# A change to a kernel

A Trainium2 kernel in Tile for eight cores. Each change is traced through the code before it is run; then its result is given, and at the end why.

## The inputs

From the reference program:

~~~python
kernel_name = 'mk_decoder_postln_d1_seqx_r8_0e14db'
~~~

The reference program's inputs, by name, type and shape, before any split over the cores:

~~~text
x: bfloat16 [32, 56, 128]
ctx_1024: bfloat16 [32, 1500, 128]
L0_attn_w_attn: bfloat16 [128, 384]
L0_attn_b_attn: bfloat16 [384]
L0_attn_w_proj: bfloat16 [128, 128]
L0_attn_b_proj: bfloat16 [128]
L0_xattn_wq: bfloat16 [128, 128]
L0_xattn_wk: bfloat16 [128, 128]
L0_xattn_wv: bfloat16 [128, 128]
L0_xattn_wo: bfloat16 [128, 128]
L0_xattn_rel_bias: bfloat16 [32, 16]
L0_ffn_w1_w: bfloat16 [512, 128]
L0_ffn_w1_s: bfloat16 [512]
L0_ffn_w2_w: bfloat16 [512, 128]
L0_ffn_w2_s: bfloat16 [512]
L0_ffn_h1_w: bfloat16 [512, 512]
L0_ffn_h1_s: bfloat16 [512]
L0_ffn_h2_w: bfloat16 [512, 512]
L0_ffn_h2_s: bfloat16 [512]
L0_ffn_w3_w: bfloat16 [128, 512]
L0_ffn_w3_s: bfloat16 [128]
~~~

## The kernel

This version passes the check below.

~~~python
import ml_dtypes
import numpy as np
import concourse.bass as bass
from concourse import mybir
BF = mybir.dt.bfloat16
F32 = mybir.dt.float32
I32 = mybir.dt.int32
ET = mybir.EngineType
ACTF = mybir.ActivationFunctionType
ALU = mybir.AluOpType
AX = mybir.AxisListType
NB, T, D, S, H = 4, 56, 128, 1500, 16
NT, P = 12, 125
EPS = 1e-5
CORES = ("core_a", "core_b", "hbm")
def input_shard_spec():
    spec = {
        "x": (CORES, None, None),
        "ctx_1024": (CORES, None, None),
    }
    for n in ("w1", "w2", "h1", "h2", "w3"):
        spec[f"L0_ffn_{n}_w"] = (CORES, None)
        spec[f"L0_ffn_{n}_s"] = (CORES,)
    return spec
def _bucket(rp):
    b = 16 if rp > 0 else 0
    a = abs(rp)
    if a < 8:
        return b + a
    return b + 7 + sum(a >= lim for lim in (8, 12, 16, 23, 32, 46, 64, 91))
def _consts():
    c = np.zeros((128, 138), np.float32)
    for p in range(128):
        c[p, (p % 64) // 8] = 1.0
        c[p, 8 + (p // 8) % 2] = 1.0
    for k in range(56):
        c[56 + k, 10 + k] = 1.0
    o = np.zeros((32, 305), np.float32)
    for k in range(305):
        o[_bucket(k - 55), k] = 1.0
    return c.astype(ml_dtypes.bfloat16), o.astype(ml_dtypes.bfloat16)
def _toep(td, j):
    a = td[:, :]
    return bass.AP(tensor=a.tensor, offset=a.offset + P * j, ap=[[1, P], [305, 16], [1, 56]])
def kernel(tc, ins, outs):
    nc = tc.nc
    c1, c2 = _consts()
    cblob = nc.inline_tensor(c1, name="kconsts")
    oblob = nc.inline_tensor(c2, name="konehot")
    with (
        tc.sbuf_pool(name="cst", bufs=1) as cp,
        tc.sbuf_pool(name="wk", bufs=3) as wp,
        tc.manual_schedule(engines={ET.PE, ET.Activation, ET.DVE, ET.Pool}),
    ):
        _body(tc, ins, outs, cp, wp, cblob, oblob)
def _body(tc, ins, outs, cp, wp, cblob, oblob):
    nc = tc.nc
    pe, act, dve, pool, sp = nc.tensor, nc.scalar, nc.vector, nc.gpsimd, nc.sync
    x, ctx = ins["x"], ins["ctx_1024"]
    out = outs[0]
    def sb(shape, name, dt=BF):
        return cp.tile(shape, dt, name=name)
    def load(eng, shape, src, name, dt=BF):
        t = cp.tile(shape, dt, name=name)
        eng.dma_start(out=t[:], in_=src)
        return t
    act.preload_act_table_set("exp_and_others")
    identt = sb([128, 128], "identt")
    pool.memset(identt[:], 0.0)
    pool.affine_select(
        out=identt[:], in_=identt[:], compare_op=ALU.not_equal, fill=1.0, base=0,
        pattern=[[-1, 128]], channel_multiplier=1,
    )
    mask = sb([112, 112], "mask")
    pool.memset(mask[:], 0.0)
    pool.affine_select(
        out=mask[:], in_=mask[:], compare_op=ALU.is_ge, fill=-1e12, base=0,
        pattern=[[-1, 112]], channel_multiplier=1,
    )
    pool.affine_select(
        out=mask[:, 0:56], in_=mask[:, 0:56], compare_op=ALU.is_ge, fill=-1e12, base=55,
        pattern=[[0, 56]], channel_multiplier=-1,
    )
    mhalf = sb([128, 1], "mhalf", F32)
    pool.memset(mhalf[:], -0.5)
    xn = load(sp, [112, 2, 128], x[:, :, :].rearrange("(j i) t c -> (i t) j c", j=2), "xn")
    wat = load(act, [128, 384], ins["L0_attn_w_attn"][:, :], "wat")
    bcol = load(sp, [128, 3], ins["L0_attn_b_attn"][:].rearrange("(k p) -> p k", p=128), "bcol")
    rel = sb([32, 2, 16], "rel")
    rtab = ins["L0_xattn_rel_bias"]
    wpj = load(act, [128, 128], ins["L0_attn_w_proj"][:, :], "wpj")
    cst = load(act, [128, 138], cblob[:, :], "cst")
    bprj = load(pool, [1, 128], ins["L0_attn_b_proj"][:].unsqueeze(0), "bprj")
    pool.dma_start(out=rel[:, 0, :], in_=rtab[:, :])
    pool.dma_start(out=rel[:, 1, :], in_=rtab[31:32, :].to_broadcast([32, 16]))
    ident = identt[:]
    id112 = identt[0:112, 0:112]
    m8 = cst[:, 0:8]
    mpar = cst[:, 8:10]
    upper = cst[0:112, 10:138]
    ctxn = [sb([P, NT, 128], f"ctxn{b}") for b in range(NB)]
    ctxT = [sb([128, NT * P + 4], f"ctxT{b}") for b in range(NB)]
    kT = [sb([128, NT * P + 4], f"kT{b}") for b in range(NB)]
    vaug = [sb([128, NT, 8, 17], f"vaug{b}") for b in range(NB)]
    qbd = [sb([128, 8, 56], f"qbd{b}") for b in range(NB)]
    def load_ctx(b):
        sp.dma_start(out=ctxn[b][:, 0:2, :], in_=ctx[b, 0:250, :].rearrange("(j p) c -> p j c", p=P))
        sp.dma_start(out=ctxn[b][:, 2:12, :], in_=ctx[b, 250:1500, :].rearrange("(p j) c -> p j c", p=P))
    relx = sb([32, 16], "relx")
    tabr = sb([16, 305], "tabr")
    load_ctx(0)
    wkx = load(sp, [128, 128], ins["L0_xattn_wk"][:, :], "wkx")
    wqx = load(sp, [128, 128], ins["L0_xattn_wq"][:, :], "wqx")
    load_ctx(1)
    wvx = load(sp, [128, 128], ins["L0_xattn_wv"][:, :], "wvx")
    oneh = load(act, [32, 305], oblob[:, :], "oneh")
    w1n = load(sp, [64, 128], ins["L0_ffn_w1_w"][:, :], "w1n")
    w2n = load(sp, [64, 128], ins["L0_ffn_w2_w"][:, :], "w2n")
    h1n = load(sp, [64, 512], ins["L0_ffn_h1_w"][:, :], "h1n")
    h2n = load(sp, [64, 512], ins["L0_ffn_h2_w"][:, :], "h2n")
    w3n = load(sp, [16, 512], ins["L0_ffn_w3_w"][:, :], "w3n")
    load_ctx(2)
    won = load(sp, [128, 128], ins["L0_xattn_wo"][:, :], "won")
    load_ctx(3)
    scl = sb([64, 5], "scl")
    for b in range(NB):
        pool.memset(ctxT[b][:, NT * P :], 0.0)
        pool.memset(kT[b][:, NT * P :], 0.0)
    for k, wn in enumerate(("w1", "w2", "h1", "h2", "w3")):
        n = 16 if wn == "w3" else 64
        pool.dma_start(out=scl[0:n, k : k + 1], in_=ins[f"L0_ffn_{wn}_s"][:].unsqueeze(1))
    warm = sb([128, 512], "warm")
    dve.memset(warm[:], 0.0)
    ones1 = sb([1, 112], "ones1")
    dve.memset(ones1[:], 1.0)
    pool.tensor_tensor(rel[:, 0, :], rel[:, 0, :], rel[:, 1, :], ALU.subtract)
    NW = 30
    wts = [sb([P, H, 64], f"wt{i}") for i in range(NW)]
    for b in range(2):
        pool.memset(vaug[b][:, :, :, 16:17], 1.0)
    def wt(shape, name, dt=F32):
        return wp.tile(shape, dt, name=name, tag=name)
    def rsqrt(var, n, y=None):
        v = wt([112, 1], "rv")[0:n]
        y = y if y is not None else wt([112, 1], "ry")[0:n]
        pool.tensor_scalar(v, var, EPS, 1.0, ALU.add, ALU.mult)
        pool.tensor_tensor(y, v, mhalf[0:n, :], ALU.pow)
        return y
    def rsqrt_steps(var, n):
        v, y, a = [wt([112, 1], "c" + c)[0:n] for c in "vya"]
        c0, c1, c2 = 1.93118686, -1.36474145, 0.43356232
        k = float(np.sqrt(c2))
        steps = [
            lambda: dve.tensor_scalar(v, var, EPS, None, ALU.add),
            lambda: dve.tensor_scalar(y.bitcast(I32), v.bitcast(I32), -0.5, float(0x5F313F5F), ALU.mult, ALU.add),
            lambda: dve.tensor_tensor(a, y, y, ALU.mult),
            lambda: dve.scalar_tensor_tensor(a, a, k, v, ALU.mult, ALU.mult),
            lambda: dve.scalar_tensor_tensor(a, a, c1 / k, a, ALU.add, ALU.mult),
            lambda: dve.scalar_tensor_tensor(y, a, c0, y, ALU.add, ALU.mult),
        ]
        return y, steps
    def stats(src, n):
        st, mv = wt([112, 6], "st"), wt([112, 2], "mv")
        dve.bn_stats(st[0:n], src)
        dve.bn_aggr(mv[0:n], st[0:n])
        return mv
    wmp = tc.psum_pool(name="wm", bufs=1)
    chp = tc.psum_pool(name="ch", bufs=4)
    flp = tc.psum_pool(name="fl", bufs=3)
    wm_pool, ch_pool, fl_pool = wmp.__enter__(), chp.__enter__(), flp.__enter__()
    def ch(shape, dt=F32):
        return ch_pool.tile(shape, dt, name="ch", tag="ch")
    def fl(shape, dt=F32):
        return fl_pool.tile(shape, dt, name="fl", tag="fl")
    x1 = sb([112, 2, 128], "x1")
    x1T = sb([128, 2, 112], "x1T")
    xT = sb([128, 2, 112], "xT")
    rsd = 1.0 / float(np.sqrt(np.float32(128)))
    xb = sb([112, 2, 128], "xb", F32)
    vp = sb([112, 2, 128], "vp")
    wvp = sb([128, 128], "wvp")
    wvT = sb([128, 128], "wvT")
    bvb = sb([128, 112], "bvb")
    eb = sb([P, 2, H, 56], "eb")
    qTs = [sb([128, 112], f"qTs{j}") for j in range(2)]
    kTs = [sb([128, 112], f"kTs{j}") for j in range(2)]
    def x_transpose(j):
        tp = ch([128, 112], BF)
        pe.transpose(tp[:], xn[:, j, :], id112)
        dve.tensor_copy(xT[:, j, :], tp[:])
    def attn_qk(j, mk, on_act):
        if on_act:
            ps = [mk([128, 112])[:] for _ in range(2)]
        else:
            p2 = mk([128, 2, 112])
            ps = [p2[:, 0, :], p2[:, 1, :]]
        for k in range(2):
            pe.matmul(ps[k], lhsT=wat[:, k * 128 : k * 128 + 128], rhs=xT[:, j, :], start=True, stop=True)
        dve.tensor_scalar(qTs[j][:], ps[0], bcf[:, 0:1], rsd, ALU.add, ALU.mult)
        if on_act:
            act.activation(kTs[j][:], ps[1], ACTF.Identity, bias=bcf[:, 1:2])
        else:
            dve.tensor_scalar(kTs[j][:], ps[1], bcf[:, 1:2], None, ALU.add)
    nm = [sb([112, 1], f"nm{j}", F32) for j in range(2)]
    sm = [sb([112, 1], f"sm{j}", F32) for j in range(2)]
    rs = [sb([112, 1], f"rs{j}", F32) for j in range(2)]
    pex = [sb([112, 112], f"pex{j}") for j in range(2)]
    yv = [sb([112, 128], f"yv{j}", F32) for j in range(2)]
    def attn_soft(j, mk):
        sps = mk([112, 112])
        pe.matmul(sps[:], lhsT=id112, rhs=mask[:], start=True, stop=False)
        pe.matmul(sps[:], lhsT=qTs[j][:], rhs=kTs[j][:], start=False, stop=True)
        dve.tensor_reduce(nm[j][:], sps[:], AX.X, ALU.max, negate=True)
        return sps
    def attn_exp(j, sps):
        act.activation(pex[j][:], sps[:], ACTF.Exp, bias=nm[j][:], accum_out=sm[j][:])
    def attn_pT(j, mk):
        tp = mk([112, 112], BF)
        pe.transpose(tp[:], pex[j][:], id112)
        dve.reciprocal(rs[j][:], sm[j][:])
        pT = sb([112, 112], f"pT{j}")
        dve.tensor_copy(pT[:], tp[:])
        return pT
    def attn_av_mm(j, mk, pT):
        ps = mk([112, 128])
        pe.matmul(ps[:], lhsT=pT[:], rhs=vp[:, j, :], start=True, stop=True)
        return ps
    def attn_av_dve(j, ps):
        dve.scalar_tensor_tensor(yv[j][:], ps[:], rs[j][:], xb[:, j, :], ALU.mult, ALU.add)
        return stats(yv[j][:], 112)
    def attn_x1_dve(j, mv, r):
        dve.tensor_scalar(x1[:, j, :], yv[j][:], mv[:, 0:1], r, ALU.subtract, ALU.mult)
    def attn_x1_tr(j, mk):
        tp = mk([128, 112], BF)
        pe.transpose(tp[:], x1[:, j, :], id112)
        dve.tensor_copy(x1T[:, j, :], tp[:])
    def ctx_tr(mk, b, r, e, n=4):
        tp = mk([128, 8, 128], BF)
        for i in range(n):
            pe.transpose(tp[:, i, 0:P], ctxn[b][:, r * 4 + i, :], ident[0:P, 0:P])
        e(ctxT[b][:, r * 4 * P : (r * 4 + n) * P].rearrange("p (i s) -> p i s", s=P), tp[:, 0:n, 0:P])
    def k_proj(mk, b, r, e):
        ps = mk([128, 512])
        pe.matmul(ps[:, 0:500], lhsT=wkx[:], rhs=ctxT[b][:, r * 500 : r * 500 + 500], start=True, stop=True)
        e(kT[b][:, r * 500 : r * 500 + 500], ps[:, 0:500])
    def v_proj(mk, b, r):
        ps = mk([128, 4, 128])
        for i in range(4):
            o = (r * 4 + i) * P
            pe.matmul(ps[:, i, :], lhsT=ctxT[b][:, o : o + 128], rhs=wvx[:], start=True, stop=True)
        dve.tensor_copy(vaug[b][:, r * 4 : r * 4 + 4, :, 0:16], ps[:].rearrange("p i (w e) -> p i w e", e=16))
    def q_proj(mk, b):
        ps = mk([128, 56])
        pe.matmul(ps[:], lhsT=G[:], rhs=dg[:, b * 56 : b * 56 + 56], start=True, stop=True)
        q_mask(b, ps[:])
    def q_mask(b, q):
        dve.tensor_tensor(
            qbd[b][:],
            q.unsqueeze(1).to_broadcast([128, 8, 56]),
            m8.unsqueeze(2).to_broadcast([128, 8, 56]),
            ALU.mult,
        )
    wps = wm_pool.tile([128, 512], F32, name="wps", tag="wps")
    def warmup(n, w=128):
        for _ in range(n):
            pe.matmul(wps[:, 0:w], lhsT=warm[:, 0:128], rhs=warm[:, 0:w], start=True, stop=True)
    bcf = sb([128, 3], "bcf", F32)
    id32 = sb([112, 112], "id32", F32)
    cen = sb([128, 128], "cen")
    wqc = sb([128, 128], "wqc")
    G = sb([112, 128], "G", F32)
    dg = sb([112, 112], "dg", F32)
    yT = sb([128, 112], "yT")
    dve.tensor_scalar(cen[:], ident, 1.0 / 128.0, None, ALU.subtract)
    dve.tensor_copy(id32[:], id112)
    warmup(4, 512)
    x_transpose(0)
    dve.tensor_copy(bcf[:], bcol[:])
    warmup(4)
    x_transpose(1)
    attn_qk(0, ch, True)
    dve.tensor_copy(bvb[:], bcol[:, 2:3].to_broadcast([128, 112]))
    tp = fl([128, 128], BF)
    pe.transpose(tp[:], wat[:, 256:384], ident)
    act.copy(wvT[:], tp[:])
    warmup(2)
    sps = attn_soft(0, ch)
    ps = fl([128, 128])
    pe.matmul(ps[:], lhsT=wvT[:], rhs=wpj[:], start=True, stop=True)
    act.copy(wvp[:], ps[:])
    attn_exp(0, sps)
    warmup(3)
    ps = fl([112, 2, 128])
    for j in range(2):
        pe.matmul(ps[:, j, :], lhsT=xT[:, j, :], rhs=wvp[:], start=True, stop=True)
    dve.tensor_copy(vp[:, 0, :], ps[:, 0, :])
    xp = ch([112, 2, 128])
    def xbias(j):
        pe.matmul(xp[:, j, :], lhsT=id112, rhs=xn[:, j, :], start=True, stop=False)
        pe.matmul(xp[:, j, :], lhsT=bvb[:], rhs=wpj[:], start=False, stop=False)
        pe.matmul(xp[:, j, :], lhsT=ones1[:], rhs=bprj[:], start=False, stop=True)
    xbias(0)
    act.copy(xb[:, 0, :], xp[:, 0, :])
    pT = attn_pT(0, ch)
    act.copy(vp[:, 1, :], ps[:, 1, :])
    ctx_tr(fl, 0, 0, dve.tensor_copy)
    ps_av = attn_av_mm(0, ch, pT)
    ps = ch([128, 128])
    pe.matmul(ps[:], lhsT=cen[:], rhs=wqx[:], start=True, stop=True)
    act.copy(wqc[:], ps[:])
    xbias(1)
    act.copy(xb[:, 1, :], xp[:, 1, :])
    ctx_tr(fl, 0, 1, act.copy)
    dve.scalar_tensor_tensor(yv[0][:], ps_av[:], rs[0][:], xb[:, 0, :], ALU.mult, ALU.add)
    tp = ch([128, 112])
    pe.transpose(tp[:], yv[0][:], id32[:])
    ctx_tr(fl, 0, 2, act.copy)
    mv = stats(yv[0][:], 112)
    r = rsqrt(mv[:, 1:2], 112)
    dve.tensor_copy(yT[:], tp[:])
    k_proj(fl, 0, 0, act.copy)
    gp = ch([112, 128])
    pe.matmul(gp[:], lhsT=yT[:], rhs=wqc[:], start=True, stop=True)
    dve.tensor_copy(G[:], gp[:])
    k_proj(fl, 0, 1, act.copy)
    dve.tensor_scalar(dg[:], id32[:], r, None, ALU.mult)
    ctx_tr(fl, 1, 0, dve.tensor_copy)
    q_proj(ch, 0)
    k_proj(fl, 0, 2, dve.tensor_copy)
    act.activation(relx[:], rel[:, 0, :], ACTF.Exp)
    ctx_tr(fl, 1, 2, act.copy)
    ctx_tr(fl, 1, 1, dve.tensor_copy)
    x1late = lambda: attn_x1_dve(0, mv, r)
    for b in range(2, 4):
        pool.memset(vaug[b][:, :, :, 16:17], 1.0)
    for i in range(NW):
        pool.memset(wts[i][:, :, 56:64], 1.0)
    sclf = sb([64, 5], "sclf", F32)
    pool.tensor_copy(sclf[:, 0:4], scl[:, 0:4])
    pool.tensor_copy(sclf[0:16, 4:5], scl[0:16, 4:5])
    for k, w in enumerate((w1n, w2n, h1n, h2n, w3n)):
        n = 16 if k == 4 else 64
        pool.tensor_scalar(w[:], w[:], sclf[0:n, k : k + 1], 1.0, ALU.mult, ALU.mult)
    wom = sb([128, 2, 128], "wom")
    mparf = sb([128, 2], "mparf", F32)
    pool.tensor_copy(mparf[:], mpar)
    for par in range(2):
        pool.tensor_scalar(wom[:, par, :], won[:], mparf[:, par : par + 1], 1.0, ALU.mult, ALU.mult)
    flp.__exit__(None, None, None)
    chp.__exit__(None, None, None)
    wmp.__exit__(None, None, None)
    mspm = tc.psum_pool(name="ms", bufs=2, reuse_waits="tile")
    scpm = tc.psum_pool(name="sc", bufs=3, reuse_waits="tile")
    msp, scp = mspm.__enter__(), scpm.__enter__()
    def ms(shape, dt=F32):
        return msp.tile(shape, dt, name="ms", tag="ms")
    wmine = sb([128, 704], "wmine")
    wall = sb([128, 11, 8, 64], "wall")
    def ffn_weights():
        tp = ms([128, 704], BF)
        pe.transpose(tp[:, 0:64], w1n[:], ident[0:64, 0:64])
        pe.transpose(tp[:, 64:128], w2n[:], ident[0:64, 0:64])
        for q, w in enumerate((h1n, h2n)):
            for k in range(4):
                o = 128 + q * 256 + k * 64
                pe.transpose(tp[:, o : o + 64], w[:, k * 128 : k * 128 + 128], ident[0:64, 0:64])
        for k in range(4):
            o = 640 + k * 16
            pe.transpose(tp[:, o : o + 16], w3n[:, k * 128 : k * 128 + 128], ident[0:16, 0:16])
        dve.tensor_copy(wmine[:], tp[:])
        with tc.collective(replica_groups=[list(range(8))], shared_outs=[wall[:]], sems=1) as cc:
            cc.remote_dma_broadcast_einops(
                wall[:],
                wmine[:].rearrange("p (k f) -> p k f", f=64),
                remote_sem=cc.sems[0],
                repeat="R p k f -> S p k R f",
            )
            cc.wait_inc(cc.sems[0], 16, acquire=[wall[:]])
    def W12(k, m):
        return wall[:, k, 2 * m : 2 * m + 2, :].rearrange("p r f -> p (r f)")
    def HW(q, k, m):
        return wall[:, 2 + q * 4 + k, 2 * m : 2 * m + 2, :].rearrange("p r f -> p (r f)")
    def W3(k):
        return wall[:, 10, :, k * 16 : k * 16 + 16]
    aTp = sb([128, 304], "aT")
    pool.memset(aTp[:], 0.0)
    aT = aTp[:, 0:224].rearrange("p (u q t) -> p u q t", u=2, q=2)
    aTu = sb([128, 2, 2, 56], "aTu")
    x2U = [sb([112, 128], "x2U0"), sb([128, 128], "x2U1"), sb([128, 128], "x2U2")]
    for u in (1, 2):
        pool.memset(x2U[u][:], 0.0)
    x2T = [sb([128, 112], "x2T0"), sb([128, 56], "x2T1"), sb([128, 56], "x2T2")]
    chk = sb([128, 48], "chk", F32)
    recs = chk[:, 16:48].rearrange("p (b k) -> p b k", k=8)
    pool.memset(chk[:, 0:16], 1.0)
    pool.tensor_copy(chk[0:32, 0:16], relx[:])
    rng = sb([128, 48], "rng", F32)
    out_rng = sb([128, 48], "out_rng")
    def range_check(a, c):
        pool.tensor_scalar(rng[:, a:c], chk[:, a:c], 1e-30, 1e10, ALU.max, ALU.min)
        pool.tensor_tensor(out_rng[:, a:c], rng[:, a:c], chk[:, a:c], ALU.subtract)
    pvt = {}
    def fin_norm(b):
        o = pvt.pop(b)
        an = sb([128, 8, 16], f"an{b}")
        dve.reciprocal(recs[:, b, :], o[:, :, 16])
        dve.tensor_tensor(an[:], o[:, :, 0:16], recs[:, b, :].unsqueeze(2).to_broadcast([128, 8, 16]), ALU.mult)
        return an
    def fin_tr(b, mk, an):
        tp = mk([128, 2, 64], BF)
        pe.transpose(tp[:].rearrange("p q t -> p (q t)"), an[:].rearrange("p w d -> p (w d)"), ident)
        dst = aTu[:, :, b, :] if b < 2 else aT[:, b - 2, :, :]
        dve.tensor_copy(dst, tp[:, :, 0:56])
    def finish(b, mk):
        fin_tr(b, mk, fin_norm(b))
    def unit_mm(u, mk):
        y2 = unit_x1(u, mk)
        unit_av(u, y2)
        return y2
    def unit_x1(u, mk):
        y2 = mk([112 if u == 0 else 128, 128])
        lhsT = (id112, ident[0:112, :], upper)[u]
        pe.matmul(y2[:], lhsT=lhsT, rhs=x1[:, 0 if u == 0 else 1, :], start=True, stop=False)
        return y2
    def unit_av(u, y2):
        for par in range(2):
            o = (u - 1) * 112 + par * 56
            lhsT = aTu[:, par].rearrange("p b t -> p (b t)") if u == 0 else aTp[:, o : o + 128]
            pe.matmul(y2[:], lhsT=lhsT, rhs=wom[:, par, :], start=False, stop=(par == 1))
    def unit_tr(u, mk):
        n = 112 if u == 0 else 56
        tp = mk([128, n], BF)
        pe.transpose(tp[:], x2U[u][0:n], ident[0:n, 0:n])
        dve.tensor_copy(x2T[u][:], tp[:])
    ustate = {}
    def unit_a(u):
        n = 112 if u == 0 else 56
        y2 = unit_mm(u, ms)
        y2s = sb([n, 128], f"y2s{u}", F32)
        dve.tensor_copy(y2s[:], y2[0:n])
        mv = stats(y2s[:], n)
        ustate[u] = (y2s, mv, rsqrt(mv[0:n, 1:2], n))
    def unit_x(u):
        n = 112 if u == 0 else 56
        y2s, mv, r = ustate[u]
        dve.tensor_scalar(x2U[u][0:n], y2s[:], mv[0:n, 0:1], r, ALU.subtract, ALU.mult)
    hA1 = sb([128, 4, 112], "hA1")
    def early_w12(p):
        ps = ms([128, 2, 2, 112])
        for k in range(2):
            for m in range(2):
                pe.matmul(ps[:, k, m, :], lhsT=W12(k, 2 * p + m), rhs=x2T[0][:], start=True, stop=True)
        e = wt([128, 2, 112], "e")
        act.activation(e[:], ps[:, 0], ACTF.Tanh, scale=0.5)
        def a():
            dve.scalar_tensor_tensor(e[:], e[:], 1.0, ps[:, 0], ALU.add, ALU.mult)
        def b():
            dve.scalar_tensor_tensor(hA1[:, 2 * p : 2 * p + 2, :], e[:], 0.5, ps[:, 1], ALU.mult, ALU.mult)
        return a, b
    def scores(g, keep):
        b, i = divmod(g, NT)
        ps = scp.tile([128, 2, 512], F32, name="sc", tag="sc")
        for _ in range(keep):
            pe.matmul(ps[:, 0, 0:448], lhsT=ident, rhs=ctxT[0][:, 0:448], start=True, stop=True)
        for q in range(2):
            pe.matmul(
                ps[:, q, 0:448],
                lhsT=kT[b][64 * q : 64 * q + 64, i * P : i * P + 128],
                rhs=qbd[b][64 * q : 64 * q + 64].rearrange("p h t -> p (h t)"),
                start=True,
                stop=True,
            )
        act.activation(
            wts[g % NW][:, :, 0:56].rearrange("p (q h) t -> p q h t", q=2),
            ps[0:P, :, 0:448].rearrange("p q (h t) -> p q h t", t=56),
            ACTF.Exp,
        )
    def ebm(b, i):
        w = wts[(b * NT + i) % NW]
        pool.tensor_tensor(w[:, :, 0:56], w[:, :, 0:56], eb[:, i, :, ::-1], ALU.mult)
    def pv(g):
        b, i = divmod(g, NT)
        if i == 2:
            pvt[b] = ms([128, 8, 17])
        w = wts[g % NW]
        for k in range(8):
            pe.matmul(
                pvt[b][:, k, :],
                lhsT=w[:, 2 * k : 2 * k + 2, :].rearrange("p h t -> p (h t)"),
                rhs=vaug[b][0:P, i, k, :],
                start=(i == 2 and k == 0),
                stop=(i == (11 if b == 3 else 1)),
                skip_group_check=True,
            )
    st = {}
    def tab():
        tbp = ms([16, 305])
        pe.matmul(tbp[:], lhsT=relx[:], rhs=oneh[:], start=True, stop=True)
        dve.tensor_copy(tabr[:], tbp[:])
        td = nc.dram_tensor("toep", [16, 305], BF)
        sp.dma_start(out=td[:, :], in_=tabr[:])
        for j in range(2):
            sp.dma_start(out=eb[:, j], in_=_toep(td, j))
    def X2():
        attn_qk(1, ms, False)
    def X3():
        st["s"] = attn_soft(1, ms)
        attn_exp(1, st["s"])
    def X5():
        st["pT"] = attn_pT(1, ms)
    def X6():
        st["mv"] = attn_av_dve(1, attn_av_mm(1, ms, st["pT"]))
        st["r"] = rsqrt(st["mv"][:, 1:2], 112)
    def Q23():
        ps = ms([128, 112])
        pe.matmul(ps[:], lhsT=wqx[:], rhs=x1T[:, 1, :], start=True, stop=True)
        q_mask(2, ps[:, 0:56])
        st["q3"] = lambda: q_mask(3, ps[:, 56:112])
    def X7a():
        attn_x1_dve(1, st["mv"], st["r"])
    def X7b():
        attn_x1_tr(1, ms)
    def PVs(b, a, c):
        return [lambda g=b * NT + i: pv(g) for i in range(a, c)]
    def Tj(b):
        return [lambda: ctx_tr(ms, b, 0, dve.tensor_copy, 8), lambda: ctx_tr(ms, b, 2, dve.tensor_copy)]
    def Kj(b):
        return [lambda r=r: k_proj(ms, b, r, dve.tensor_copy) for r in range(3)]
    def Vj(b):
        return [lambda r=r: v_proj(ms, b, r) for r in range(3)]
    Qj = [lambda b=b: q_proj(ms, b) for b in range(NB)]
    EB = [[lambda b=b, i=i: ebm(b, i) for i in range(2)] for b in range(NB)]
    FN = [lambda b=b: st.__setitem__(("an", b), fin_norm(b)) for b in range(NB)]
    FT = [lambda b=b: fin_tr(b, ms, st[("an", b)]) for b in range(NB)]
    T1, T2, T3 = Tj(1), Tj(2), Tj(3)
    K1, K2, K3 = Kj(1), Kj(2), Kj(3)
    V0, V1, V2, V3 = Vj(0), Vj(1), Vj(2), Vj(3)
    def PVo(b, *ii):
        return [lambda g=b * NT + i, f=(b, i): pv(g) for i in ii]
    y2s1 = sb([56, 128], "y2s1", F32)
    st1, mv1 = sb([56, 6], "st1", F32), sb([56, 2], "mv1", F32)
    def y21_mm():
        y21 = unit_mm(1, ms)
        dve.tensor_copy(y2s1[:], y21[0:56])
        dve.bn_stats(st1[:], y2s1[:])
        dve.bn_aggr(mv1[:], st1[:])
        st["r1"] = rsqrt(mv1[:, 1:2], 56, sb([56, 1], "r1", F32)[:])
    def x2u1():
        dve.tensor_scalar(x2U[1][0:56], y2s1[:], mv1[:, 0:1], st["r1"], ALU.subtract, ALU.mult)
    plan = [
        [K1[0], tab],
        [K1[1], x1late, X2],
        [K1[2], X3],
        [Qj[1], X5, V0[0]],
        [X6, V0[1], ffn_weights],
        [V0[2], T2[1]],
        [T2[0]] + PVo(0, 2, 3) + EB[0],
        [K2[0]] + PVo(0, 4, 5, 6) + [X7a],
        [X7b, K2[1]] + PVo(0, 7, 8, 9),
        [K2[2]] + PVo(0, 10, 11, 0, 1) + [FN[0], Q23],
        [FT[0], lambda: st["q3"](), V1[0], V1[1]] + EB[1],
        [T3[0], V1[2]],
        [T3[1], K3[0]] + PVo(1, 2, 3),
        [K3[1]] + PVo(1, 4, 5, 6) + EB[2],
        [K3[2]] + PVo(1, 7, 8, 9),
        [V2[0]] + PVo(1, 10, 11, 0, 1) + [FN[1]],
        [FT[1], V2[1]],
        [lambda: unit_a(0), V2[2]] + PVo(2, 2, 3),
        [V3[0]] + PVo(2, 4, 5, 6, 7),
        [V3[1], lambda: unit_x(0)] + PVo(2, 8, 9, 10, 11) + EB[3],
        [lambda: unit_tr(0, ms)] + PVo(2, 0, 1) + [FN[2], lambda: range_check(0, 40), V3[2]],
        PVo(3, 2, 3, 4, 5),
        [FT[2]] + PVo(3, 6, 7, 8) + [y21_mm],
        PVo(3, 9, 0, 1, 10) + [x2u1],
    ]
    before = {21: lambda: [f() for f in early_w12(0)], 23: lambda: [f() for f in early_w12(1)]}
    for k, jobs in enumerate(plan):
        if k in before:
            before[k]()
        for g in range(3 if k == 0 else 2):
            g += 2 * k + (k > 0)
            if g < NB * NT:
                scores(g, int(g % 2 and k in (1, 2, 3, 22)))
        for f in jobs:
            f()
    act.preload_act_table_set("gelu_and_others")
    hB1 = sb([128, 4, 112], "hB1")
    hC = [sb([128, 4, 112], "hC0"), sb([128, 4, 128], "hC1"), sb([128, 4, 128], "hC2")]
    for u in (1, 2):
        pool.memset(hC[u][:, :, 56:128], 0.0)
    def hid(mk, q, src, n, ms_=range(4), ps=None):
        ps = ps if ps is not None else mk([128, 4, n])
        for m in ms_:
            for k in range(4):
                pe.matmul(ps[:, m, :], lhsT=HW(q, k, m), rhs=src[:, k, :], start=(k == 0), stop=(k == 3))
        return ps
    ps = scp.tile([128, 2, 512], F32, name="sc", tag="sc")
    pe.matmul(ps[:, 0, :], lhsT=ident, rhs=ctxT[0][:, 0:512], start=True, stop=True)
    for f in PVo(3, 11):
        f()
    st2, mv2 = sb([56, 6], "st2", F32), sb([56, 2], "mv2", F32)
    o3 = pvt.pop(3)
    an3 = sb([128, 8, 16], "an3")
    dve.reciprocal(recs[:, 3, :], o3[:, :, 16])
    dve.tensor_tensor(an3[:], o3[:, :, 0:16], recs[:, 3, :].unsqueeze(2).to_broadcast([128, 8, 16]), ALU.mult)
    range_check(40, 48)
    scpm.__exit__(None, None, None)
    mspm.__exit__(None, None, None)
    fxp = tc.psum_pool(name="fx", bufs=1, reuse_waits="tile")
    fx_pool = fxp.__enter__()
    def fa(shape, dt=F32):
        return fx_pool.tile(shape, dt, name="fa", tag="fa")
    def fb(shape, dt=F32):
        return fx_pool.tile(shape, dt, name="fb", tag="fb")
    tlp = tc.psum_pool(name="tl", bufs=6, reuse_waits="tile")
    tl_pool = tlp.__enter__()
    def tl(shape, dt=F32):
        return tl_pool.tile(shape, dt, name="tl", tag="tl")
    def w12(u):
        uv = [tl([128, 4, 56]) for _ in range(2)]
        for k in range(2):
            for m in range(4):
                pe.matmul(uv[k][:, m, :], lhsT=W12(k, m), rhs=x2T[u][:], start=True, stop=True)
        th = sb([128, 4, 56], f"th{u}", F32)
        act.activation(th[:], uv[0][:], ACTF.Tanh, scale=0.5)
        return uv, th
    def silu(u, uv, th):
        h = sb([128, 4, 56], f"hA_{u}")
        dve.scalar_tensor_tensor(th[:], th[:], 1.0, uv[0][:], ALU.add, ALU.mult)
        dve.scalar_tensor_tensor(h[:], th[:], 0.5, uv[1][:], ALU.mult, ALU.mult)
        return h
    def gelu(src, n, name):
        h = sb([128, 4, n], name)
        act.activation(h[:], src[:], ACTF.Gelu)
        return h
    def w3_out(u):
        n, w = (112, 112) if u == 0 else (56, 128)
        y3 = (fa, fb, tl)[u]([w, 128])
        pe.matmul(y3[:], lhsT=id112 if u == 0 else ident, rhs=x2U[u][:], start=True, stop=False)
        for k in range(4):
            pe.matmul(y3[:], lhsT=hC[u][:, k, :], rhs=W3(k), start=False, stop=(k == 3))
        return y3
    fin = [sb([112, 128], "fin0"), sb([56, 128], "fin1"), sb([56, 128], "fin2")]
    every = [sb([112, 8, 128], "every0"), sb([56, 8, 128], "every1"), sb([56, 8, 128], "every2")]
    outv = out[:, :, :].rearrange("(r q) t c -> q t r c", q=4)
    outv2 = out[:, :, :].rearrange("(r j i) t c -> j (i t) r c", j=2, i=2)
    def hid_loop(q, src, ps):
        with tc.For_i(0, 4, 1) as m:
            for k in range(4):
                pe.matmul(
                    ps[:, bass.ds(m, 1), :].squeeze(1),
                    lhsT=wall[:, 2 + q * 4 + k, bass.ds(2 * m, 2), :].rearrange("p r f -> p (r f)"),
                    rhs=src[:, k, :],
                    start=(k == 0),
                    stop=(k == 3),
                )
    def exact_attention(y2, r2):
        act.preload_act_table_set("exp_and_others")
        kd = nc.dram_tensor("kd", [NB, 128, NT * P + 4], BF)
        qd = nc.dram_tensor("qd", [NB, 128, 448], BF)
        vd = nc.dram_tensor("vd", [NB, NT, P, 136], BF)
        ld = nc.dram_tensor("ld", [NT, P, H, 56], BF)
        kc, qc = sb([128, 128], "kc"), sb([128, 448], "qc")
        vc, lc = sb([P, 8, 17], "vc"), sb([P, H, 56], "lc")
        pool.memset(lc[:], 0.0)
        for i in range(2, NT):
            sp.dma_start(out=ld[i], in_=lc[:])
        for b in range(NB):
            sp.dma_start(out=kd[b], in_=kT[b][:])
            sp.dma_start(out=qd[b], in_=qbd[b][:].rearrange("p h t -> p (h t)"))
            sp.dma_start(
                out=vd[b].rearrange("i p f -> p i f"), in_=vaug[b][0:P].rearrange("p i k f -> p i (k f)")
            )
        tbp = fa([16, 305])
        pe.matmul(tbp[:], lhsT=rel[:, 0, :], rhs=oneh[:], start=True, stop=True)
        tbl = sb([16, 305], "tbl")
        dve.tensor_copy(tbl[:], tbp[:])
        td = nc.dram_tensor("toepl", [16, 305], BF)
        sp.dma_start(out=td[:, :], in_=tbl[:])
        for j in range(2):
            sp.dma_start(out=ld[j], in_=_toep(td, j))
        mx = sb([128, 2, 8, 56], "mx", F32)
        top = sb([128, 2, 8, 56], "top", F32)
        sh = sb([P, 2, 8, 56], "sh", F32)
        acc = sb([128, 8, 17], "acc", F32)
        aAll = sb([128, 2, NB, 56], "aAll")
        pool.memset(mx[:], -1e30)
        def logits(b, i):
            sp.dma_start(out=kc[:], in_=kd[bass.ds(b, 1), :, bass.ds(i * P, 128)].squeeze(0))
            sp.dma_start(out=lc[:], in_=ld[bass.ds(i, 1)].squeeze(0))
            for q in range(2):
                ps = fa([128, 448])
                pe.matmul(
                    ps[:],
                    lhsT=kc[64 * q : 64 * q + 64, :],
                    rhs=qc[64 * q : 64 * q + 64, :],
                    start=True,
                    stop=True,
                )
                dve.tensor_tensor(
                    sh[:, q],
                    ps[0:P].rearrange("p (h t) -> p h t", t=56),
                    lc[:, 8 * q : 8 * q + 8, ::-1],
                    ALU.add,
                )
        with tc.For_i(0, NB, 1) as b:
            dve.memset(mx[0:P], -1e30)
            dve.memset(acc[:], 0.0)
            sp.dma_start(out=qc[:], in_=qd[bass.ds(b, 1)].squeeze(0))
            with tc.For_i(0, NT, 1) as i:
                logits(b, i)
                dve.tensor_tensor(mx[0:P], mx[0:P], sh[:], ALU.max)
            pool.partition_all_reduce(
                top[:].rearrange("p q h t -> p (q h t)"),
                mx[:].rearrange("p q h t -> p (q h t)"),
                128,
                bass.bass_isa.ReduceOp.max,
            )
            with tc.For_i(0, NT, 1) as i:
                logits(b, i)
                dve.tensor_tensor(sh[:], sh[:], top[0:P], ALU.subtract)
                w = wts[0]
                act.activation(w[:, :, 0:56].rearrange("p (q h) t -> p q h t", q=2), sh[:], ACTF.Exp)
                sp.dma_start(
                    out=vc[:].rearrange("p k f -> p (k f)"),
                    in_=vd[bass.ds(b, 1), bass.ds(i, 1)].squeeze(0).squeeze(0),
                )
                o = fb([128, 8, 17])
                for k in range(8):
                    pe.matmul(
                        o[:, k, :],
                        lhsT=w[:, 2 * k : 2 * k + 2, :].rearrange("p h t -> p (h t)"),
                        rhs=vc[:, k, :],
                        start=(k == 0),
                        stop=True,
                        skip_group_check=True,
                    )
                dve.tensor_tensor(acc[:], acc[:], o[:], ALU.add)
            rc = wt([128, 8], "rc")
            dve.reciprocal(rc[:], acc[:, :, 16])
            an = wt([128, 8, 16], "anx", BF)
            dve.tensor_tensor(an[:], acc[:, :, 0:16], rc[:].unsqueeze(2).to_broadcast([128, 8, 16]), ALU.mult)
            tp = fa([128, 2, 64], BF)
            pe.transpose(tp[:].rearrange("p q t -> p (q t)"), an[:].rearrange("p w d -> p (w d)"), ident)
            dve.tensor_copy(aAll[:, :, bass.ds(b, 1), :].squeeze(2), tp[:, :, 0:56])
        dve.tensor_copy(aTu[:], aAll[:, :, 0:2, :])
        dve.tensor_copy(aT.rearrange("p u q t -> p q u t"), aAll[:, :, 2:4, :])
        for u in range(3):
            n = 112 if u == 0 else 56
            y = unit_mm(u, fa)
            mv = stats(y[0:n], n)
            r = rsqrt(mv[0:n, 1:2], n)
            dst = x2U[u][0:n] if u < 2 else y2[0:n]
            dve.tensor_scalar(dst, y[0:n], mv[0:n, 0:1], r, ALU.subtract, ALU.mult)
        dve.memset(mv2[:, 0:1], 0.0)
        dve.memset(r2, 1.0)
        unit_tr(0, fa)
        unit_tr(1, fa)
        uv = [fa([128, 4, 112]), fb([128, 4, 112])]
        for k in range(2):
            for m in range(4):
                pe.matmul(uv[k][:, m, :], lhsT=W12(k, m), rhs=x2T[0][:], start=True, stop=True)
        th = sb([128, 4, 112], "th0")
        act.activation(th[:], uv[0][:], ACTF.Tanh, scale=0.5)
        dve.scalar_tensor_tensor(th[:], th[:], 1.0, uv[0][:], ALU.add, ALU.mult)
        dve.scalar_tensor_tensor(hA1[:], th[:], 0.5, uv[1][:], ALU.mult, ALU.mult)
        act.preload_act_table_set("gelu_and_others")
        ps = fa([128, 4, 112])
        hid_loop(0, hA1, ps)
        act.activation(hB1[:], ps[:], ACTF.Gelu)
    xt1 = tl([128, 128], BF)
    pe.transpose(xt1[:], x2U[1][:], ident)
    ps = hid(tl, 0, hA1, 112, range(2))
    fin_tr(3, tl, an3)
    dve.tensor_copy(x2T[1][:], xt1[:, 0:56])
    y2 = unit_x1(2, tl)
    cps = tl([1, 48])
    pe.matmul(cps[:], lhsT=vaug[0][:, 0, 0, 16:17], rhs=out_rng[:], start=True, stop=True)
    hid(tl, 0, hA1, 112, range(2, 3), ps)
    unit_av(2, y2)
    hid(tl, 0, hA1, 112, range(3, 4), ps)
    cjk = sb([1, 48], "cjk")
    cnt = sb([1, 1], "cnt", F32)
    act.activation(cjk[:], cps[:], ACTF.Copy, accum_out=cnt[:])
    act.activation(hB1[:], ps[:], ACTF.Gelu)
    dve.bn_stats(st2[:], y2[0:56])
    dve.bn_aggr(mv2[:], st2[:])
    r2 = rsqrt(mv2[:, 1:2], 56, sb([56, 1], "r2", F32)[:])
    unsafe = nc.values_load(cnt[:].bitcast(I32))
    with tc.If(unsafe != 0, preferred_fallthrough_block=False):
        exact_attention(y2, r2)
    ps0 = [tl([128, 2, 112]) for _ in range(2)]
    def hid_m(p, m):
        for k in range(4):
            pe.matmul(ps0[p][:, m, :], lhsT=HW(1, k, 2 * p + m), rhs=hB1[:, k, :], start=(k == 0), stop=(k == 3))
    def gelu_c(p):
        act.activation(hC[0][:, 2 * p : 2 * p + 2, :], ps0[p][:], ACTF.Gelu)
    uv1, th1 = w12(1)
    hid_m(0, 0)
    hid_m(0, 1)
    gelu_c(0)
    dve.tensor_scalar(x2U[2][0:56], y2[0:56], mv2[0:56, 0:1], r2, ALU.subtract, ALU.mult)
    hid_m(1, 0)
    xt2 = tl([128, 128], BF)
    pe.transpose(xt2[:], x2U[2][:], ident)
    hid_m(1, 1)
    gelu_c(1)
    hA_1 = sb([128, 4, 56], "hA_1")
    dve.scalar_tensor_tensor(th1[:], th1[:], 1.0, uv1[0][:], ALU.add, ALU.mult)
    dve.tensor_copy(x2T[2][:], xt2[:, 0:56])
    dve.scalar_tensor_tensor(hA_1[:], th1[:], 0.5, uv1[1][:], ALU.mult, ALU.mult)
    uv2, th2 = w12(2)
    y30 = w3_out(0)
    def hid_p(q, src):
        ps = [tl([128, 2, 56]) for _ in range(2)]
        for kk in range(2):
            for mm in range(2):
                for m in range(2):
                    for k in range(2):
                        pe.matmul(
                            ps[mm][:, m, :],
                            lhsT=HW(q, 2 * kk + k, 2 * mm + m),
                            rhs=src[:, 2 * kk + k, 0:56],
                            start=(kk == 0 and m == 0 and k == 0),
                            stop=(kk == 1 and k == 1),
                            skip_group_check=True,
                        )
        return ps
    def gelu_p(ps, h):
        for mm in range(2):
            act.activation(h[:, 2 * mm : 2 * mm + 2, 0:56], ps[mm][:], ACTF.Gelu)
    hB_1, hB_2 = sb([128, 4, 56], "hB_1"), sb([128, 4, 56], "hB_2")
    ps1 = hid_p(0, hA_1)
    st0, mv0 = sb([112, 6], "st0", F32), sb([112, 2], "mv0", F32)
    hA_2 = sb([128, 4, 56], "hA_2")
    dve.scalar_tensor_tensor(th2[:], th2[:], 1.0, uv2[0][:], ALU.add, ALU.mult)
    dve.bn_stats(st0[:], y30[:])
    dve.scalar_tensor_tensor(hA_2[:], th2[:], 0.5, uv2[1][:], ALU.mult, ALU.mult)
    dve.bn_aggr(mv0[:], st0[:])
    gelu_p(ps1, hB_1)
    ps = hid_p(0, hA_2)
    gelu_p(ps, hB_2)
    r0 = rsqrt(mv0[:, 1:2], 112)
    ps = hid_p(1, hB_1)
    gelu_p(ps, hC[1])
    ps = hid_p(1, hB_2)
    gelu_p(ps, hC[2])
    y31 = w3_out(1)
    mvf = sb([56, 2, 2], "mvf", F32)
    rf1, steps1 = rsqrt_steps(mvf[:, 0, 1:2], 56)
    stf = [sb([56, 6], f"stf{k}", F32) for k in range(2)]
    with tc.collective(replica_groups=[list(range(8))], shared_outs=[e[:] for e in every], sems=3) as cc:
        def send(u, y, m, r, parts):
            dve.tensor_scalar(fin[u][:], y[0 : 112 if u == 0 else 56], m, r, ALU.subtract, ALU.mult)
            cc.remote_dma_broadcast_einops(every[u][:], fin[u][:], remote_sem=cc.sems[u], repeat="R p f -> S p R f")
            cc.wait_inc(cc.sems[u], 16, acquire=[every[u][:]])
            for q, dst, src in parts:
                q.dma_start(out=dst, in_=src)
        send(0, y30, mv0[:, 0:1], r0, [(sp, outv2[0][:, 0:4], every[0][:, 0:4])])
        y32 = w3_out(2)
        dve.bn_stats(stf[0][:], y31[0:56])
        dve.bn_aggr(mvf[:, 0, :], stf[0][:])
        dve.bn_stats(stf[1][:], y32[0:56])
        steps1[0]()
        steps1[1]()
        dve.bn_aggr(mvf[:, 1, :], stf[1][:])
        rf2 = rsqrt(mvf[:, 1, 1:2], 56)
        for f in steps1[2:]:
            f()
        send(1, y31, mvf[:, 0, 0:1], rf1, [(sp, outv[2], every[1][:])])
        after = sb([1, 1], "after")
        act.copy(after[:], fin[1][0:1, 0:1])
        act.dma_start(out=outv2[0][:, 4:8], in_=every[0][:, 4:8])
        send(2, y32, mvf[:, 1, 0:1], rf2, [(sp, outv[3], every[2][:])])
    tlp.__exit__(None, None, None)
    fxp.__exit__(None, None, None)
~~~

## The check

Each version is built for the chip and then run in the instruction-level simulator with its race detector on. The run must end, and the outputs must be finite and agree with the reference within bounds. A version can fail by a data race, a semaphore race, a deadlock, NaN or inf, wrong values, a read of memory that it has not written, or a refusal by the build. The simulator fills memory that was never written with NaN and refuses most reads of bytes that still belong to an earlier tile. Tile gives a tile its slot at its first write; tiles of one tag take their slots in the order in which the code first writes them, while other ready work may be reordered; a deadlock over slots is found when the kernel is built. The race detector takes semaphore waits and drains, with what follows from them, as order. Queue order serves between TensorE's matmuls and transposes, except in the row-tile case below; on another engine it does not order a compute instruction's write after an earlier compute instruction's read, whatever the distance. It also counts as data races, when nothing orders them, two engines on one PSUM bank and 32-partition quadrant, reads included; two matmuls from different row tiles of one tiling mode into one bank and quadrant; and two Pool instructions in which different Q7 cores both read or both write the same 16 partitions, the cores being counted from each operand's start partition. A wait on an engine's compute instruction covers its earlier compute instructions. Most reads of SBUF or PSUM bytes last written under another tensor's name are refused, padding included.

## Change 1, to the kernel above

~~~diff
--- before.py
+++ after.py
@@ -289,11 +289,6 @@
     pe.matmul(ps[:], lhsT=wvT[:], rhs=wpj[:], start=True, stop=True)
     act.copy(wvp[:], ps[:])
     attn_exp(0, sps)
-    warmup(3)
-    ps = fl([112, 2, 128])
-    for j in range(2):
-        pe.matmul(ps[:, j, :], lhsT=xT[:, j, :], rhs=wvp[:], start=True, stop=True)
-    dve.tensor_copy(vp[:, 0, :], ps[:, 0, :])
     xp = ch([112, 2, 128])
     def xbias(j):
         pe.matmul(xp[:, j, :], lhsT=id112, rhs=xn[:, j, :], start=True, stop=False)
@@ -301,8 +296,13 @@
         pe.matmul(xp[:, j, :], lhsT=ones1[:], rhs=bprj[:], start=False, stop=True)
     xbias(0)
     act.copy(xb[:, 0, :], xp[:, 0, :])
+    ps = fl([112, 2, 128])
+    for j in range(2):
+        pe.matmul(ps[:, j, :], lhsT=xT[:, j, :], rhs=wvp[:], start=True, stop=True)
+    act.copy(vp[:, 0, :], ps[:, 0, :])
     pT = attn_pT(0, ch)
     act.copy(vp[:, 1, :], ps[:, 1, :])
+    warmup(1)
     ctx_tr(fl, 0, 0, dve.tensor_copy)
     ps_av = attn_av_mm(0, ch, pT)
     ps = ch([128, 128])
@@ -326,7 +326,6 @@
     dve.tensor_scalar(dg[:], id32[:], r, None, ALU.mult)
     ctx_tr(fl, 1, 0, dve.tensor_copy)
     q_proj(ch, 0)
-    k_proj(fl, 0, 2, dve.tensor_copy)
     act.activation(relx[:], rel[:, 0, :], ACTF.Exp)
     ctx_tr(fl, 1, 2, act.copy)
     ctx_tr(fl, 1, 1, dve.tensor_copy)
@@ -548,11 +547,11 @@
     def x2u1():
         dve.tensor_scalar(x2U[1][0:56], y2s1[:], mv1[:, 0:1], st["r1"], ALU.subtract, ALU.mult)
     plan = [
-        [K1[0], tab],
-        [K1[1], x1late, X2],
-        [K1[2], X3],
-        [Qj[1], X5, V0[0]],
-        [X6, V0[1], ffn_weights],
+        [lambda: k_proj(ms, 0, 2, dve.tensor_copy), K1[0]],
+        [tab, x1late, X2],
+        [K1[1], X3],
+        [K1[2], X5, V0[0]],
+        [Qj[1], X6, V0[1], ffn_weights],
         [V0[2], T2[1]],
         [T2[0]] + PVo(0, 2, 3) + EB[0],
         [K2[0]] + PVo(0, 4, 5, 6) + [X7a],
@@ -580,7 +579,7 @@
         for g in range(3 if k == 0 else 2):
             g += 2 * k + (k > 0)
             if g < NB * NT:
-                scores(g, int(g % 2 and k in (1, 2, 3, 22)))
+                scores(g, int(g % 2 and k in (4, 5, 6, 22)))
         for f in jobs:
             f()
     act.preload_act_table_set("gelu_and_others")
~~~

### Trace

1. Hunks in the diff's order.
 - Hunk 1 removes `warmup(3)`, the `fl([112, 2, 128])` tile, its two matmuls and the DVE copy into `vp[:, 0, :]` from before `xp = ch(...)`.
 - Hunk 2 puts the tile and matmuls back after `act.copy(xb[:, 0, :], ...)`, makes the vp0 copy an ACT copy, and adds `warmup(1)` before `ctx_tr(fl, 0, 0, ...)`.
 - Hunk 3 removes `k_proj(fl, 0, 2, dve.tensor_copy)`, the writer of `kT[0][:, 1000:1500]`.
 - Hunk 4 runs that projection from `ms` as the first job of plan row 0. `tab` moves to row 1, K1[1] to row 2, K1[2] to row 3 and Qj[1] to row 4.
 - Hunk 5 moves the `keep` matmuls from k 1, 2, 3 to k 4, 5, 6.

2. Hunks 1 and 2, names. Does `act.copy(vp[:, 1, :], ps[:, 1, :])` still see the right `ps`? The last binding before it is the `fl([112, 2, 128])`. `xbias` writes `xp`, and `attn_pT` has a local `tp`. Before that binding, `ps` was the [128,128] tile, whose only reader `act.copy(wvp[:], ps[:])` is already issued. The matmul operands `xT[:, j, :]` come from `x_transpose(0)` and `x_transpose(1)`, and `wvp` comes from that ACT copy. Every operand has its writer first.

3. Is the ACT copy legal? It reads fp32 PSUM at partition 0, 112 partitions, and writes bf16 SBUF. The Trainium skill's PSUM page lets ScalarE read PSUM, and its narrow-write warning concerns output into PSUM only. The destination `vp` is SBUF. Both halves of the tile are written by matmuls with start and stop before either copy. The second `start=True` clears bits over the bank, but no group is open there and the j=0 data stays.

4. Could the move close a cycle among engines? PE order is: wvT·wpj, xbias(0), vp matmuls, transpose of pex[0], warmup, context transposes. ACT order is: wvp copy, exp 0, xb0 copy, vp0 copy, vp1 copy. DVE goes from the max reduction to the reciprocal and pT copy.
 - xbias(0) needs `bvb`, `ones1`, `bprj` and `xn`, all issued earlier.
 - Exp 0 needs the DVE reduction, which needs only earlier PE work.
 - The vp matmuls need the wvp copy, which stands before exp 0 on ACT.
 - The pex transpose needs exp 0.
 Every wait points back in program order.

5. Slots of `fl`, 3 buffers: wvT tile 1, wvp tile 2, vp tile 3, ctx_tr(0,0) tile 4, ctx_tr(0,1) tile 5, ctx_tr(0,2) tile 6. Tile 4 needs the wvT copy done, tile 5 the wvp copy, and tile 6 both ACT vp copies, which were issued before it. Slots of `ch`, 4 buffers: sps is fifth, xp sixth, the pT tile seventh, av eighth, the wqc tile ninth, the yv transpose tenth. That order is untouched. Should the tenth take xp's slot, its last reader `act.copy(xb[:, 1, :], ...)` is issued before that transpose. `warmup(1)` writes `wps` from `warm`. No instruction reads `wps`, and only PE writes it.

6. A bank conflict on `xp`? The xb0 read by ACT and the later xbias(1) write by PE touch the same bank. Both stand in this order as before, and Tile serialises same-bank pairs of two engines within a tensor. The vp matmuls are in another tile, hence another bank. vp0 is then read by `attn_av_mm(0, ...)`, a tracked RAW dependency on ACT.

7. Hunks 3 and 4: does any scores call read `kT[0]` columns from 1000 on before they are written? Row 0 runs scores 0, 1 and 2 first; g=2 reads 250:378. Then the first job writes 1000:1500. Row 1 has g=3 and 4: g=3 reads 375:503, written by r=0 and r=1 before the loop. Row 2 has g=5 and 6, and g=6 reads 750:878. Row 3 has g=7 and 8, and g=7 reads 875:1003, crossing 1000. That is the earliest need, and the write is three rows back. g=11 reads 1375:1503, whose tail past 1500 comes from the Pool memset.

8. Batch 1: row 5 has g=11 and 12. g=12 needs `qbd[1]` and `kT[1][:, 0:128]`. Qj[1] is now in row 4, after scores 9 and 10 but before row 5, and K1[0] is in row 0. g=15 reads 375:503 and runs in row 7, g=19 reads 875:1003 in row 9; K1[1] (row 2) and K1[2] (row 3) precede both. All three parts of `ctxT[1]` are still transposed before the pool exit. Qj[1] reads `G` and `dg[:, 56:112]`, both whole by then. This margin is one row, yet it is enough.

9. `tab` in row 1: does `ebm` read `eb` too soon? `eb` is first read by EB[0] in row 6, and the DMA calls that write it are traced in row 1. `relx` is produced before the loop and `oneh` is loaded. `x1late` stays in row 1, ahead of X6 in row 4, and the `mv` and `ry` tiles (3 buffers per tag) hold their data until it has read them. The closure's `mv` and `r` are not rebound in `_body` before the call.

10. `ms`, 2 buffers, first writes: kp(0,2), K1[0]; tbp, the X2 tile; K1[1], sps; K1[2], the X5 tile, V0[0]; Qj[1], av, V0[1], the ffn tile. There is one more tile before `pvt[0]` than formerly, so does parity matter? From row 6 `pvt[0]` holds one slot while T2, K2 and X7b tiles pass through the other. That works only when the allocator takes a free slot, which is what Tile describes. sps is released by the reduction and `attn_exp`, both issued in row 2. K1[2] takes the slot freed by K1[1]'s DVE copy, and X5 may take sps's. No wait reaches a later instruction.

11. Might the changed bank of `pvt` upset accumulation? `start=(i == 2 and k == 0)` clears the whole bank across all four quadrants, since M is 128. The other seven column groups then overwrite first and add afterwards, in either bank. The first `ms` tiles sit over retired `wm`/`ch` banks. `reuse_waits="tile"` supplies waits per tile, and every read range was written under the new name: 0:500 for k_proj, all 305 columns for tbp. The later `fx` and `tl` pools overlay these under the same setting.

12. Hunk 5: `keep` is 1 for g=9, 11 and 13. The added matmul reads `ctxT[0][:, 0:448]`, complete before the loop, and writes `ps[:, 0, 0:448]` of the same sc tile. The q=0 matmul with `start=True` then overwrites it. The first uses 128 rows and the second 64 rows at row 0, both including row group 0, in TensorE order. The q=1 matmul goes to the other bank, so no two row tiles meet in one bank. The same bank pairing stands at k=22.

13. Weighing: no new operand is illegal, no read goes ahead of its writer, and each slot wait looks backward. The riskiest new access is g=7's read of `kT[0][:, 875:1003]`, closed by `lambda: k_proj(ms, 0, 2, dve.tensor_copy)` in row 0. Next is g=12's read of `qbd[1]`, closed by Qj[1] in row 4. What remains is the unseen behaviour of slot reuse over the retired pools. The forecast is a pass.

Verdict before the run: it passes the check (chance of passing: 90 in 100).

### Result

The version passed the check.

## Why change 1 passed

A near version read memory that it had not written, or went out of bounds:

~~~text
concourse.bass_interp.WorkerFailure: Worker process crashed during simulation: 1 (exit code 1), 2 (exit code 1), 3 (exit code 1), 4 (exit code 1), 5 (exit code 1), 6 (exit code 1), 7 (exit code 1), 8 (exit code 1)
Worker 1 raised RuntimeError: Attempt to read data for sbuf tensor qbd1_150 (id: 33) accessed memory that's uninitialized
(The other workers' errors are in this exception's `raised`, and on stderr.)
~~~

From that version to this one:

~~~diff
--- before.py
+++ after.py
@@ -552,6 +552,6 @@
         [K1[1], X3],
         [K1[2], X5, V0[0]],
-        [X6, V0[1], ffn_weights],
-        [V0[2], T2[1], Qj[1]],
+        [Qj[1], X6, V0[1], ffn_weights],
+        [V0[2], T2[1]],
         [T2[0]] + PVo(0, 2, 3) + EB[0],
         [K2[0]] + PVo(0, 4, 5, 6) + [X7a],
~~~

The rule comes from the code and the near version's message: SBUF that a matmul reads must be written earlier in program order, because Tile orders a read only after writes already traced.

The tight place is `qbd[1]`. In the rows used here, row k of `plan` first traces its scores, g = 2k+1 and 2k+2 for k > 0, and then its jobs. Row 5 therefore starts with g = 11 and 12. `divmod(12, 12)` gives b = 1, i = 0, so g = 12 reads `qbd[1]`. Its only writer before that is `q_mask` inside `q_proj(ms, 1)`, which is `Qj[1]`.

In the passing version, `[Qj[1], X6, V0[1], ffn_weights]` is row 4. It is traced after scores 9 and 10 and before score 12. The near version had `Qj[1]` at the end of row 5, `[V0[2], T2[1], Qj[1]]`, after score 12. Its message names `qbd1_150` as uninitialized, which fits exactly that read. The one difference between the two is the row of `Qj[1]`.

The other moved writers are also in time. `kT[0][:, 1000:1500]` is written in row 0 and first needed by g = 7 in row 3, which reads 875:1003. `K1[1]` in row 2 precedes g = 15 in row 7, and `K1[2]` in row 3 precedes g = 19 in row 9.

The trace in hindsight. The forecast was right. Step 8 decided it: it puts g = 12 in row 5 and `Qj[1]` in row 4, and calls the margin one row, which is what the near version used up. Step 13 ranks the read by g = 7, three rows clear, above this one, though the near run shows the `qbd[1]` read is the tight one. Steps 10 and 11 rest partly on allocator behaviour that is not printed: which free slot is taken, and which retired banks lie below. The pass settles for the build and simulator that no slot deadlock or stale PSUM read arises. It settles nothing about the chip.

To carry over. When a producer job moves between rows of a software-pipelined plan, compute the first row whose scores read its buffer and whether scores are traced before jobs in that row. The producer must stand in an earlier row, so the same row is already too late here.
